# A change to a kernel

A Trainium2 kernel in Tile. Each change is traced through the code before it is run; then its result is given, and at the end why.

## The inputs

From the reference program:

~~~python
kernel_name = 'mk_conv_seq_d2_conv_nchw512_ba0c9a'
def setup_inputs(seed: int = 0):
    np.random.seed(seed)
    _w = jnp.asarray
    def _rec_inputs():
        import jax
        import jax.numpy as jnp
        _gk = jax.random.key(seed)
        x = -0.0003929 + 0.9999 * jax.random.normal(jax.random.fold_in(_gk, 1), (8, 512, 64, 64), jnp.float32)
        return x
    x = _rec_inputs()
    def _L0_conv_setup():
        import jax, jax.numpy as jnp
        import numpy as np
        B, C, H, W = (8, 512, 64, 64)
        K = 8
        def conv1x1(x, w, b):
            return jnp.einsum('bchw,oc->bohw', x, w) + b[None, :, None, None]
        def maxpool2x2(x):
            b, c, h, w = x.shape
            return x.reshape(b, c, h // 2, 2, w // 2, 2).max(axis=(3, 5))
        key = jax.random.key(seed)
        ks = jax.random.split(key, 9)
        Cqk, Cv = (C // K, C // 2)
        sc = lambda fan_in: 1.0 / np.sqrt(fan_in)
        return {'x': jax.random.normal(ks[0], (B, C, H, W), jnp.float32), 'Wf': jax.random.normal(ks[1], (Cqk, C), jnp.float32) * sc(C), 'bf': jnp.zeros((Cqk,), jnp.float32), 'Wg': jax.random.normal(ks[2], (Cqk, C), jnp.float32) * sc(C), 'bg': jnp.zeros((Cqk,), jnp.float32), 'Wh': jax.random.normal(ks[3], (Cv, C), jnp.float32) * sc(C), 'bh': jnp.zeros((Cv,), jnp.float32), 'Wv': jax.random.normal(ks[4], (C, Cv), jnp.float32) * sc(Cv), 'bv': jnp.zeros((C,), jnp.float32), 'gamma': jnp.float32(0.5)}
    _L0_conv_all = _L0_conv_setup()
    _L0_conv_in = {k: v for k, v in _L0_conv_all.items() if k in ('Wf', 'bf', 'Wg', 'bg', 'Wh', 'bh', 'Wv', 'bv', 'gamma', )}
    del _L0_conv_all
    def _L1_conv_setup():
        import jax, jax.numpy as jnp
        import numpy as np
        PARAM = 10.0
        EPS = 1e-10
        def delu(x):
            return PARAM * jax.nn.relu(x) + jnp.exp(PARAM * jnp.minimum(x, 0.0))
        key = jax.random.key(seed)
        ks = jax.random.split(key, 8)
        B, C, H, W = (8, 512, 64, 64)
        d = C // 8
        x = jax.random.normal(ks[0], (B, C, H, W), dtype=jnp.float32)
        wq = jax.random.normal(ks[1], (d, C), dtype=jnp.float32) * 0.02
        bq = jnp.zeros((d,), dtype=jnp.float32)
        wk = jax.random.normal(ks[2], (d, C), dtype=jnp.float32) * 0.02
        bk = jnp.zeros((d,), dtype=jnp.float32)
        wv = jax.random.normal(ks[3], (C, C), dtype=jnp.float32) * 0.02
        bv = jnp.zeros((C,), dtype=jnp.float32)
        gamma = jnp.zeros((1,), dtype=jnp.float32) + 0.5
        return {'x': x, 'wq': wq, 'bq': bq, 'wk': wk, 'bk': bk, 'wv': wv, 'bv': bv, 'gamma': gamma}
    _L1_conv_all = _L1_conv_setup()
    _L1_conv_in = {k: v for k, v in _L1_conv_all.items() if k in ('wq', 'bq', 'wk', 'bk', 'wv', 'bv', 'gamma', )}
    del _L1_conv_all
    return {
        "x": x,
        "L0_conv_Wf": _L0_conv_in["Wf"],
        "L0_conv_bf": _L0_conv_in["bf"],
        "L0_conv_Wg": _L0_conv_in["Wg"],
        "L0_conv_bg": _L0_conv_in["bg"],
        "L0_conv_Wh": _L0_conv_in["Wh"],
        "L0_conv_bh": _L0_conv_in["bh"],
        "L0_conv_Wv": _L0_conv_in["Wv"],
        "L0_conv_bv": _L0_conv_in["bv"],
        "L0_conv_gamma": _L0_conv_in["gamma"],
        "L1_conv_wq": _L1_conv_in["wq"],
        "L1_conv_bq": _L1_conv_in["bq"],
        "L1_conv_wk": _L1_conv_in["wk"],
        "L1_conv_bk": _L1_conv_in["bk"],
        "L1_conv_wv": _L1_conv_in["wv"],
        "L1_conv_bv": _L1_conv_in["bv"],
        "L1_conv_gamma": _L1_conv_in["gamma"],
    }
~~~

## The kernel

This version passes the check below. Parts that the changes do not touch are left out, as marked.

~~~python
from contextlib import ExitStack
import concourse.bass as bass
import concourse.tile as tile
from concourse import mybir
from concourse._compat import with_exitstack
from concourse.masks import make_identity
F32 = mybir.dt.float32
AF = mybir.ActivationFunctionType
ALU = mybir.AluOpType
AX = mybir.AxisListType
PARAM = 10.0
EPS = 1e-10
# ... lines 13 to 38 left out
):
# ... lines 40 to 44 left out
    KT = C // P
    VT = CV // P
    NCHUNK = N // CH
    M = N // 4
    MT = M // P
    NT = CH // P
    TOTAL = B * NCHUNK
# ... lines 52 to 153 left out
    def run(ctx, general):
# ... lines 155 to 159 left out
        work1 = ctx.enter_context(tc.tile_pool(name="work1", bufs=1))
# ... lines 161 to 166 left out
        psum = ctx.enter_context(tc.tile_pool(name="psum", bufs=1, space=bass.MemoryType.PSUM))
        ring = {"next": 0, "of": (0, 8), "steady": False}
        def bank(name, tag=None):
            if tag is None:
                first, n = ring["of"]
                tag = f"m{first + ring['next'] % n}"
# ... lines 173 to 214 left out
        def waits(s):
            return TOTAL - NCHUNK <= s < TOTAL - 1
        def load_b(s):
            b, j = divmod(s, NCHUNK)
            if waits(s - 1) and s % 2:
# ... lines 220 to 273 left out
        def a_conv(a):
            b, j = divmod(a, NCHUNK)
            v, slots, chains, acc, todo = {}, {}, {}, {}, []
            def at(t, fn, *args):
                todo.append((t, fn, args))
# ... lines 279 to 295 left out
            def sums(first, last):
                for i, (to_, x, y, op) in enumerate(B_SUMS[first:last]):
                    e = nc.vector if s_early and first == 0 else nc.gpsimd
# ... lines 299 to 371 left out
            if s_early:
                zeroth[a] = todo[0]
                first = [todo[1]] + [x for x in todo if x[1] in (first_20, first_01, first_11_21)]
                first += [x for x in todo if x[1] is product and x[2][0] in (1, 3, 8, 14, 17, 2, 4)]
                first += todo[-3:]
                todo[:] = [x for x in todo if x not in first][1:]
                firsts[a] = sorted(first, key=lambda x: x[0])
# ... lines 379 to 438 left out
        def across(s):
# ... lines 440 to 448 left out
        def along(s, first, last):
            for to_, of in moved[s][first:last]:
# ... lines 451 to 740 left out
        def flip_x(s, k):
            if s not in flipped:
                flipped[s] = work1.tile([P, NT, CH], F32, tag="xf", name=f"xf_{s}")
# ... lines 744 to 930 left out
        def place_whole(s, tag):
# ... lines 932 to 961 left out
                u.rearrange("p (i d) -> p i d", d=D), r.unsqueeze(2).to_broadcast([P, 2 * NT, D])
            )
            sp = late[pair] = bank(f"sp_{pair}")
            for t in range(NT):
                nc.tensor.transpose(sp[:, bass.ts(t, P)], u[:, bass.ts(t, P)], ident)
        def scale(pair):
            nc.vector.tensor_tensor(qq[pair], qq[pair], late[pair], ALU.mult)
        def finish_last(pair, k):
            b, jp = divmod(pair, NCHUNK // 2)
            for e in range(2):
                pa = bank(f"pa_{pair}_{k}_{e}")
                hf = half(1 - e)
                nc.tensor.matmul(
                    pa, st[b]["kv"][hf, bass.ts(k, P)], qq[pair][hf, :], start=True, stop=True
                )
                x = x_last[2 * pair + e][k]
                if k < KT - 1:
                    nc.vector.tensor_tensor(x, x, pa, ALU.add)
                else:
                    y = scratch(f"y_{pair}_{e}")
                    nc.scalar.copy(y, pa)
                    nc.gpsimd.tensor_tensor(x, x, y, ALU.add)
        def store_last(pair, h):
            for s in (2 * pair, 2 * pair + 1):
                b, j = divmod(s, NCHUNK)
                for t, k, n in stored[s]:
                    if n == KT:
                        t, k, n = t[:, bass.ts(h, KT // 2), :], h * KT // 2, KT // 2
                    if k // (KT // 2) == h:
                        nc.sync.dma_start(out=outr[b, :, k : k + n, bass.ts(j, CH)], in_=t)
        def step(s):
            here, after = 0 <= s < TOTAL, 0 <= s + 1 < TOTAL
            a = s + LEAD
            b, j = divmod(s, NCHUNK)
            b_c = b - 1
            c_here = 0 <= b_c < B
            pair = (b_c * NCHUNK + j) // 2
            work = []
            ring["of"] = (0, 4) if s < 0 else (3, 5) if here else (0, 8)
            ring["steady"] = here and a < TOTAL
            def at(t, fn, *args):
                work.append((t, len(work), fn, args))
            if here and s <= TOTAL - NCHUNK:
                at(0.0 if a <= TOTAL else 0.5, load_b, s)
            if TOTAL - NCHUNK <= s < TOTAL - 1:
                at(24.9, load_b, s + 1)
            if 0 <= a and a + 2 < LEAD:
                at(0.0, load_a, a + 2)
            if LEAD <= a + 1 < TOTAL:
                at(32.15, load_a, a + 1)
            if c_here and here and j == 0:
                at(0.6, load_wv1, b_c)
            if here:
                ts = {
                    1: (0.0, None), 2: (1.7, 4.0), 3: (3.45, None), 6: (8.8, 10.7), 7: (10.5, 12.4),
                    4: (12.2, 14.1), 5: (13.85, 17.7),
                } if a <= TOTAL else {
                    1: (0.0, None), 2: (1.7, 4.0), 3: (3.9, None), 6: (14.4, 16.1), 7: (16.2, 17.9),
                    4: (17.9, 19.7), 5: (19.6, 22.5),
                }
                if s == 0:
                    ts.update({6: (4.0, 4.5), 7: (4.1, 4.6), 4: (4.2, 4.7), 5: (4.3, 4.8)})
                attend(s, at, ts)
                if not (a <= TOTAL and s):
                    at(-0.6, sums_of_e, s, 3)
                at(5.6 if a <= TOTAL and s else 0.3, sums_of_e, s, 4)
                if a <= TOTAL and s:
                    at(-0.1, sums_of_e, s, 2)
            if 0 <= s - 1 < TOTAL:
                late_k = waits(s - 1)
                if late_k:
                    at(21.3, features, s - 1)
                    at(24.75, features_exp, s - 1)
                    at(26.2, features_sum, s - 1)
                    at(26.25, copy_q, s - 1)
                elif here:
                    at(11.95 if a <= TOTAL else 0.1, copy_q, s - 1)
                else:
                    at(-0.5, features_exp, s - 1)
                    at(-0.4, features_sum, s - 1)
# ... lines 1042 to 1053 stand in the diff
                at(5.7 if a < TOTAL else 0.2, start_kb, b_c)
                if a < TOTAL:
                    turn_G(b_c, at, (18.65, 18.75, 38.7))
                else:
                    turn_G_now(b_c, at, 19.5)
                if a >= TOTAL:
                    make_KV(b_c, at, 21.4, 24.2, 24.2)
            if s == TOTAL - NCHUNK:
                at(8.0, late["out"])
            if c_here and here and j == 1 and a <= TOTAL:
                make_KV(b_c, at, 5.5, 5.55, 6.0)
            if c_here and here and j == 0:
                normalize(pair, at, 14.2 if a < TOTAL else 12.65, 15.95 if a < TOTAL else 13.7, 35.9 if a < TOTAL else 38.6)
            if c_here and here and j % 2 == 1 and j < NCHUNK - 1:
                normalize(pair + 1, at, 14.2 if a <= TOTAL else 12.65, 15.95 if a < TOTAL else 22.6 if a <= TOTAL else 13.7, 35.9 if a < TOTAL else 38.6)
            if c_here and here and j % 2 == 1:
                cover = a == TOTAL
                t = 21.4 if cover else 9.2 if a > TOTAL else 8.0 if j == 1 else 3.6
                finish(pair, (0, 1), at, t, 24.9 if cover else 22.6 if a >= TOTAL else 8.15 if j == 1 else 3.75)
                finish(pair, (2, 3), at, 32.4 if cover else t + 0.1, None if cover else 22.7 if a >= TOTAL else 8.206)
            if 0 <= a < TOTAL:
                if a + 2 < LEAD - 1:
                    a_conv(a + 2)
                    at(30.7, *zeroth[a + 2][1:2], *zeroth[a + 2][2])
                if a >= LEAD - 1:
                    a_conv(a)
                for t, fn, args in firsts.pop(a + 1, []) + convs.pop(a):
                    at(t, fn, *args)
                if here:
                    at(37.65, store_f, a)
                if 0 < a <= LEAD:
                    at(5.0, store_f, a - 1)
            if 0 <= s + 2 < TOTAL and s >= -1:
                at(10.0, load_f, s + 2)
            if s == -2:
                at(20.0, load_f, 0)
            if 0 <= a - 1 < TOTAL:
                early = a == NCHUNK
                if early:
                    at(29.2, a_turn, a - 1)
                else:
                    if ("pool", a - 1) in late:
                        at(6.9, late["pool", a - 1])
                    at(6.95 if here else 18.5, flip_v, a - 1)
                    at(7.0 if here else 18.7, move_v, a - 1)
                    at(22.0 if here else 20.0, join_v, a - 1)
                if a % NCHUNK == 0:
                    at(29.25 if early else 31.3, sums_of_v, (a - 1) // NCHUNK)
            if s == -2:
                at(34.3, weigh_two, 0, 0)
                at(34.4, weigh_two, 0, 2)
            if s == -1:
                for m in (2, 4, 6, 8):
                    at(17.0, sum_of_e, 0, m)
            if after:
                n = s + 1
                if here:
                    at(5.7, weigh_two, n, 0)
                    at(7.5, weigh_two, n, 2)
                    for m, t in ((2, 9.3), (4, 10.6), (6, 11.8), (8, 13.1)):
                        at(t, sum_of_e, n, m)
                if not here:
                    t, t_invert = 23.3, 23.31
                elif s == 0:
                    t, t_invert = 20.5, 20.6
                elif a == TOTAL:
                    t, t_invert = 21.2, 22.6
                elif a > TOTAL and s % 2 == 0:
                    t, t_invert = 19.55, 19.6
                elif a > TOTAL:
                    t, t_invert = 17.95, 18.0
                else:
                    t, t_invert = 14.1, 15.9
                at(t, total, n)
                at(t_invert, invert, n)
                if n < 1:
                    at(26.3, spread_now, n)
                elif by_quarters(n):
                    at(t_invert + 0.01, spread_inverses, n)
                if not general:
                    at(19.0 if t_invert == 15.9 and a < TOTAL else 26.0 if t_invert > 22 else 21.5, look, n)
                ts = {0: (28.3, 28.29, 33.5, 33.52), 1: (29.35, 29.4, 31.7, 31.8)}
                for i, t in zip((1, 0, 3, 2), ts.get(n, (36.6, 24.72, 29.2, 27.0) if a < TOTAL and c_here and j % 2 else (36.6, 24.0, 29.2, 25.2) if a < TOTAL else (24.3, 26.0, 27.3, 29.2))):
                    at(t, normalize_block, n, i // 2, i % 2)
                at(36.606 if a < TOTAL and n else 33.6, sums_of_e, n, 1)
                if a < TOTAL and n:
                    at(36.605, sums_of_e, n, 3)
                if not (a < TOTAL and n):
                    at(36.0, sums_of_e, n, 2)
            if here:
                project(s, at, *((20.9, 31.15) if a < TOTAL else (24.8, 37.6)))
                if not waits(s):
                    at(33.0 if a < TOTAL else 35.0, features, s)
                    if s < TOTAL - 1:
                        at(36.6 if a < TOTAL else 37.2, features_exp, s)
# ... lines 1149 to 1160 stand in the diff
                at(0.1, load_late)
            if not general and -7 <= s < -1:
                at(8.22, prepare_late, s + 7)
            first = TOTAL - NCHUNK
            if s == TOTAL - 4:
                at(30.0, load_wv1, B - 1)
            if s == TOTAL - 2:
                at(37.3, place_first, first)
            if s == TOTAL - 1:
                at(0.7, place_whole, first + 1, "xf")
                at(5.0, place_rest, first + 2)
                at(22.0, place_half, first + 3, "T1", "T3")
                at(22.1, place_two, first + 5)
                at(36.9, place_half, first + 4, "T2", "T4")
            if s == TOTAL:
                pairs = [first // 2 + i for i in range(NCHUNK // 2)]
                x_last[s - 1] = [x_b[s - 1][:, k, :] for k in range(KT)]
                stored[s - 1] = [(x_b[s - 1], 0, KT)]
                at(-0.45, copy_x, s - 1)
                at(0.1, turn_k, s - 1)
                at(0.2, start_kb, B - 1)
                gather(s - 1, at, 0.25, 0.35)
                at(0.4, divisors, pairs[0])
                turn_G_now(B - 1, at, 0.5)
                at(0.6, divisors, pairs[1])
                at(0.7, invert_divisors, 0)
                make_KV(B - 1, at, 0.9, 1.2, 1.2)
                at(1.0, spread, pairs[0])
                at(1.1, divisors, pairs[2])
                at(1.15, spread, pairs[1])
                at(1.25, divisors, pairs[3])
                at(1.3, scale, pairs[0])
                at(1.4, scale, pairs[1])
                at(1.6, invert_divisors, 1)
                for i, p in enumerate(pairs):
                    for k in range(KT):
                        at(7.0 + 4 * i + k, finish_last, p, k)
                    if i < 2:
                        at(8.6 + i, spread, pairs[i + 2])
                        at(10.5 + i, scale, pairs[i + 2])
                    for h in range(2):
                        at(8.5 + 4 * i + 2 * h, store_last, p, h)
            for _, _, fn, args in sorted(work, key=lambda w: w[:2]):
                fn(*args)
        if not general:
            busy = bank("busy")[:, 0:P]
            for _ in range(18):
                nc.tensor.matmul(busy, ones, ones, start=True, stop=True)
            weights = product_weights(w_fg, w_h, work1.tile([P, 2, P * 4], F32, tag="T1", name="spare").rearrange("p i n -> p (i n)").rearrange("p (i n) -> p i n", n=P))
        load_a(0)
        load_a(1)
        for a in range(2):
            if not general:
                next(weights)
                a_direct(a)
                continue
            a_conv(a)
            _, fn, args = zeroth[a]
            fn(*args)
        for _, fn, args in firsts.pop(0, []):
            fn(*args)
        for s in range(-LEAD, TOTAL + 1):
            step(s)
    ENGINES = {
        mybir.EngineType.PE, mybir.EngineType.DVE, mybir.EngineType.Activation,
        mybir.EngineType.Pool, mybir.EngineType.SP,
    }
    with ExitStack() as stack, tc.manual_schedule(engines=ENGINES):
        run(stack, general=False)
    least = const.tile([P, 1], F32, name="least")
    good = const.tile([P, 2 * TOTAL], F32, name="good")
    nc.vector.tensor_scalar(good, chk.rearrange("p c s -> p (c s)"), SAFE, None, ALU.is_lt)
    nc.vector.tensor_reduce(least, good, AX.X, ALU.min)
    with tc.tile_pool(name="row", bufs=1, space=bass.MemoryType.PSUM) as last:
        row = last.tile([1, P], F32, name="row")
        nc.tensor.transpose(row, least, ident)
        nc.vector.tensor_reduce(least[0:1], row, AX.X, ALU.min)
    bad = const.tile([1, 1], mybir.dt.int32, name="bad")
    nc.vector.tensor_scalar(bad, least[0:1], 0.5, None, ALU.is_lt)
    again = nc.values_load(bad, min_val=0, max_val=1, skip_runtime_bounds_check_because="0 or 1")
    with tc.If(again > 0):
        with ExitStack() as stack, tc.manual_schedule(engines=ENGINES):
            run(stack, general=True)
_TURNED = ["L0_conv_Wf", "L0_conv_Wg", "L0_conv_Wh", "L0_conv_Wv", "L1_conv_wq", "L1_conv_wk", "L1_conv_wv"]
_INS = [
    "x", "L0_conv_Wf", "L0_conv_bf", "L0_conv_Wg", "L0_conv_bg", "L0_conv_Wh", "L0_conv_bh",
    "L0_conv_Wv", "L0_conv_bv", "L0_conv_gamma", "L1_conv_wq", "L1_conv_bq", "L1_conv_wk",
    "L1_conv_bk", "L1_conv_wv", "L1_conv_bv", "L1_conv_gamma",
]
_OUT = ((8, 512, 64, 64), "float32")
def kernel(**inputs):
    import numpy as _np
    import concourse.bacc as _bacc
# ... lines 1254 to 1273 left out
~~~

## The check

Each version is built for the chip and then run in the instruction-level simulator with its race detector on. The run must end, and the outputs must be finite and agree with the reference within bounds. A version can fail by a data race, a semaphore race, a deadlock, NaN or inf, wrong values, a read of memory that it has not written, or a refusal by the build. The simulator fills memory that was never written with NaN and refuses most reads of bytes that still belong to an earlier tile. Tile gives a tile its slot at its first write; tiles of one tag take their slots in the order in which the code first writes them, while other ready work may be reordered; a deadlock over slots is found when the kernel is built. The race detector takes semaphore waits and drains, with what follows from them, as order. Queue order serves between TensorE's matmuls and transposes, except in the row-tile case below; on another engine it does not order a compute instruction's write after an earlier compute instruction's read, whatever the distance. It also counts as data races, when nothing orders them, two engines on one PSUM bank and 32-partition quadrant, reads included; two matmuls from different row tiles of one tiling mode into one bank and quadrant; and two Pool instructions in which different Q7 cores both read or both write the same 16 partitions, the cores being counted from each operand's start partition. A wait on an engine's compute instruction covers its earlier compute instructions. Most reads of SBUF or PSUM bytes last written under another tensor's name are refused, padding included.

## Change 1, to the kernel above

~~~diff
--- before.py
+++ after.py
@@ -1042,12 +1042,17 @@
                     at(-0.39, copy_q, s - 1)
                 if late_k:
                     at(29.3, turn_k, s - 1)
+                    for k in range(KT):
+                        at(4.5 + 0.01 * k, flip_x, s - 1, k)
+                    at(4.6, across, s - 1)
+                    at(15.0, along, s - 1, 0, 2 * NT)
                 elif here and a <= TOTAL:
                     at(12.45, move_k, s - 1)
                     for i, t in enumerate((0.3, 0.31, 0.32, 0.33, 1.8, 1.81, 12.0, 12.01)):
                         at(t, along, s - 1, i, i + 1)
                 elif here:
                     at(3.6, move_k, s - 1)
+                    at(3.7, along, s - 1, 0, 2 * NT)
                 if here:
                     gather(s - 1, at, *((30.9, 32.6) if late_k else (14.3, 16.6) if a <= TOTAL else (12.6, 13.5)))
             if c_here and here and j == 0:
@@ -1149,12 +1154,10 @@
                         at(36.65 if a < TOTAL else 37.3, features_sum, s)
                         at(36.66 if a < TOTAL else 37.4, flip_k, s)
                 if s < TOTAL - 1:
-                    t = 36.5 if a < TOTAL else 36.1
-                    for k in range(KT):
-                        at(t + 0.01 * k, flip_x, s, k)
-                    at(t + 0.05, across, s)
-                    if a >= TOTAL:
-                        at(t + 0.06, along, s, 0, 2 * NT)
+                    if not waits(s):
+                        for k in range(KT):
+                            at(36.5 + 0.01 * k, flip_x, s, k)
+                        at(36.55, across, s)
                 else:
                     at(40.4, turn_x, s)
             if not general and s == -LEAD:
~~~

### Trace

1. The hunks, in order.
   - Hunk 1, late_k branch: for chunk s-1, adds four `flip_x` at 4.5 to 4.53, `across` at 4.6 and `along` for all 2*NT moves at 15.0. This touches tag "xf" of `work1`, `x_b[s-1]` and `moved`.
   - Hunk 1, last `elif here` branch: adds `along(s-1, 0, 2*NT)` at 3.7.
   - Hunk 2: `flip_x` and `across` of chunk s stay in step s only when `not waits(s)`, now always at 36.5 to 36.55. The `along` of a >= TOTAL is removed there.

2. Constants. x is (8, 512, 64, 64), so N = 4096, C = 512 and KT = 4. The line giving CH is left out. A PSUM bank holds 512 fp32, and `bank("busy")[:, 0:P]` and the [P, CH] results point to CH = 512, hence NCHUNK = 8, NT = 4 and TOTAL = 64. `waits(s)` is then true for s = 56..62. LEAD is not printed. `cover = a == TOTAL` under `j % 2 == 1` needs an odd TOTAL-LEAD, and `early = a == NCHUNK` must fall at or before s = -1, which fits LEAD = 9. Then a == TOTAL at s = 55.

3. Is every chunk still flipped exactly once?
   - Chunk 0: step 0, a = 9, `not waits(0)`, flip at 36.5 as before. In step 1 the branch `here and a <= TOTAL` issues the eight single `along` calls. Unchanged.
   - Chunk 54: step 54 has a = 63. Its flip is at 36.5 and its `along` calls are in step 55, where a = 64 <= TOTAL. Unchanged.
   - Chunk 55: step 55 has a = 64. Before, it flipped at 36.1 and moved at 36.16. Now it flips at 36.5, and the move comes in step 56 (a = 65, `waits(55)` false) at 3.7. Every move is made once.
   - Chunks 56..62: `late_k` holds in steps 57..63, so each gets its flips at 4.5, `across` at 4.6 and `along` at 15.0.
   - Chunk 63: `turn_x` at 40.4, untouched.
   The count closes: none is lost or doubled.

4. Does the consumer still follow? `gather(s-1, at, 30.9, 32.6)` under late_k comes after 15.0 in the same step. For chunk 55, `gather` stands at 12.6, after 3.7. The order written in code is right, so no value is read before the code writes it.

5. Is `x_b[s-1]` still the tile of that chunk when the later read comes? It is indexed by chunk, and `load_b(s + 1)` stands at 24.9 in step s, before the old flip as well. The next such load, at 24.9 in step s+1, comes after 4.53. The new read falls between them. Parts of `load_b` are left out, but no printed load stands between 36.1 of step s and 4.53 of step s+1 for these chunks.

6. PSUM. In a step with `here` the ring is (3, 5), so tags m3..m7 are handed out by `ring["next"]` in emission order. The flips now stand in the new place and Tile adds the waits. The bodies that hold banks across other work are partly left out. Whether some long-held bank now collides cannot be traced from the printed lines.

7. The "xf" slot. `flip_x` has `flipped[s] = work1.tile([P, NT, CH], F32, tag="xf", ...)`, and the pool is `tc.tile_pool(name="work1", bufs=1)`. There is one slot for the tag. Who else takes it? Step TOTAL-1 = 63 has `at(0.7, place_whole, first + 1, "xf")` with first = 56, so chunk 57's x is put under tag "xf".

8. Order of first writes on "xf" at the end, before the change:
   - step 62, 36.1: `flip_x(62)` writes xf_62
   - step 62, 36.15 and 36.16: `across` and `along` use it
   - step 63, 0.7: `place_whole(57, "xf")` takes the slot once xf_62 is released.
   No flip follows, as chunk 63 goes through `turn_x`.

9. Order after the change:
   - step 62, 4.5: `flip_x(61)` and its readers
   - step 63, 0.7: `place_whole(57, "xf")`
   - step 63, 4.5: `flip_x(62, 0)`, since `waits(62)` is true (56 <= 62 < 63), first writes xf_62 under the same tag.
   The sort is by `w[:2]`, so 0.7 precedes 4.5. Tiles of one tag are first written in code order, so xf_62 needs the release of chunk 57's tile.

10. When is chunk 57's tile released? Its body is left out (lines 932 on), but its role shows in step 64. `finish_last` reads `x_last[2 * pair + e][k]` for pairs 28..31, that is chunks 56..63. It adds `pa` to x in place, and `store_last` then sends `stored[s]` to DRAM. Pair 28 has chunks 56 and 57. The last use of that tile is thus `store_last(28, 1)` at 10.5 in step 64.

11. Can that store run before xf_62 is written? `finish_last` multiplies by `st[b]["kv"]`, made by `make_KV(B - 1, at, 0.9, ...)` in step 64 after `turn_G_now(B - 1)`. G of the last image gathers all its chunks, including `gather(62)` at 30.9 in step 63. That gather takes what `across(62)` and `along(62)` made of xf_62. The chain is: xf_62 waits for the slot, the slot for the store of chunk 57, the store for `finish_last`, that for KV, KV for G, and G for the gather of chunk 62, which needs xf_62. It is a cycle.

12. Does reordering open it? The body runs under `tc.manual_schedule(engines=ENGINES)` with all five engines listed. The engine that writes xf_62 also has step 64 work behind it in its queue. Even with free reordering the data cycle of step 11 stands. Could `place_whole` take another pool's "xf"? The only printed tile with that tag is in `work1`, and the call at 0.7 sits just after the old last flip, as a reuse of the freed slot would.

13. Other places in step 63: `place_rest(58)` at 5.0 now falls between `across(62)` at 4.6 and `along(62)` at 15.0. Its tiles are left out, so no claim is made. The move of chunk 55 in step 56 meets no such placement.

14. Forecast. Coverage of chunks and the order before the gathers hold. The fault is in the single "xf" slot at step 63: chunk 57's x takes it at 0.7 and keeps it until the final stores, while `flip_x(62)` asks for it at 4.5 and those stores depend on that flip. This holds on every schedule and is found when slots are given out, before any value or race could show. The remaining doubt is the unseen body of `place_whole`.

Verdict before the run: it deadlocks (chance of passing: 5 in 100).

### Result

The version deadlocked.

~~~text
DeadlockException: Deadlock detected!
Tile xf_62_19327 (needed by I-19328, InstStreamTranspose from kernel.py::744) is waiting for a slot of tag 'xf' of pool 'work1' (bufs=1); all of that tag's slots are held by x1_57_19310.
Tile N1_63_19425 (needed by I-19426, InstMatmult from kernel.py::659) is waiting for a slot of tag 'm1' of pool 'psum' (bufs=1); all of that tag's slots are held by M4_63_19393.
If the tiles on a line above must be live at the same time, raise bufs= for their tag or give some of them another tag.
  line 1273, in kernel: with tile.TileContext(nc) as tc:
~~~

## Trying a fix

Steps 9 to 11 found this fault: the message's x1_57_19310 is chunk 57's placed x, and xf_62_19327 is the first flip of chunk 62. The m1 line likely follows from it. Chunk 62 alone must flip in step 62, before both placements.

~~~diff
--- before.py
+++ after.py
@@ -1043,8 +1043,9 @@
                 if late_k:
                     at(29.3, turn_k, s - 1)
-                    for k in range(KT):
-                        at(4.5 + 0.01 * k, flip_x, s - 1, k)
-                    at(4.6, across, s - 1)
-                    at(15.0, along, s - 1, 0, 2 * NT)
+                    if s < TOTAL - 1:
+                        for k in range(KT):
+                            at(4.5 + 0.01 * k, flip_x, s - 1, k)
+                        at(4.6, across, s - 1)
+                        at(15.0, along, s - 1, 0, 2 * NT)
                 elif here and a <= TOTAL:
                     at(12.45, move_k, s - 1)
@@ -1155,8 +1156,11 @@
                         at(36.66 if a < TOTAL else 37.4, flip_k, s)
                 if s < TOTAL - 1:
-                    if not waits(s):
+                    if not waits(s) or s == TOTAL - 2:
+                        t = 36.1 if waits(s) else 36.5
                         for k in range(KT):
-                            at(36.5 + 0.01 * k, flip_x, s, k)
-                        at(36.55, across, s)
+                            at(t + 0.01 * k, flip_x, s, k)
+                        at(t + 0.05, across, s)
+                        if waits(s):
+                            at(t + 0.06, along, s, 0, 2 * NT)
                 else:
                     at(40.4, turn_x, s)
~~~

Chunk 62 is flipped and moved at 36.1 to 36.16 of step 62, ahead of place_first at 37.3 and place_whole at 0.7, as in the passing kernel. Chunks 56 to 61 keep the late flips, and each chunk is still flipped once. What remains is a race or a slot fault that the build error hid, in the late flips or in the move of chunk 55 at 3.7; the bodies are left out, but their order before each gather holds. Chance of passing: 85 in 100.

The patched version passed the check.

The run confirms that giving xf_62 the slot ahead of chunk 57's x cures the deadlock; the patched version was not run on a chip. It gives up the late flip for chunk 62 only. "Chunk 62 alone must flip in step 62" is too strong: placing chunk 57 after the `along` at 15.0 also puts the flip first, though `place_whole` is left out. "each chunk is still flipped once" leaves out that chunk 63 goes through `turn_x`.

## Why change 1 failed

The deciding rule is the check's own: tiles of one tag are first written in the order in which the code writes them, so a later tile cannot pass an earlier one that waits on it. Before the change, the last flip and its `across` and `along` all stood in step 62, and chunk 57's x took a slot that no later flip asked for.

On a chip. The build stops while the instructions are being ordered, so no program exists and nothing reaches a chip.

The trace in hindsight. The forecast was right. Steps 8 to 11 decided it: one slot, 0.7 before 4.5, and the final stores depending on the flip of chunk 62. Step 2 guessed CH and LEAD. Steps 10 to 12 rested on the left-out bodies of `place_whole`, `make_KV` and `gather`; the message confirms which tile holds the slot, though not the chain through KV. Step 6 left the banks open; the patched version keeps the late flips of chunks 56 to 61 and passes, so they are no fault there. Step 13 left `place_rest` at 5.0 open between `across` and `along` of chunk 62; the patched version moves both ahead of it, so its run does not settle that point.

To carry over. When a first write of a tile is moved later in the code, list the other tiles of its tag in order of first write, and check that those now written first do not hold all the tag's slots while their release depends on the moved work.
